# A change to a kernel

A Trainium2 kernel in raw Bass. Each change is traced through the code before it is run; then its result is given, and at the end why.

## The inputs

From the reference program:

~~~python
kernel_name = 'mk_decoder_preln_d1_seqx_r8_65db7a'
~~~

The reference program's inputs, by name, type and shape:

~~~text
x: float32 [16, 64, 512]
ctx_4096: float32 [16, 64, 512]
L0_attn_w_q: float32 [512, 4096]
L0_attn_w_k: float32 [512, 1024]
L0_attn_w_v: float32 [512, 1024]
L0_attn_w_o: float32 [4096, 512]
L0_attn_w_lq: float32 [512, 128]
L0_attn_w_lk: float32 [128, 4096]
L0_attn_w_lv: float32 [512, 4096]
L0_attn_w_lo: float32 [4096, 512]
L0_xattn_Wq: float32 [512, 64]
L0_xattn_Wk: float32 [512, 64]
L0_xattn_Wv: float32 [512, 64]
L0_xattn_Wo: float32 [64, 512]
L0_xattn_bo: float32 [64]
L0_xattn_g: float32 [1, 64, 1]
L0_ffn_w_gate: float32 [1376, 512]
L0_ffn_w_up: float32 [1376, 512]
L0_ffn_w_down: float32 [512, 1376]
L0_ffn_ri_in: int32 [512]
L0_ffn_ri_mid: int32 [1376]
~~~

## The kernel

This version passes the check below. Parts that the changes do not touch are left out, as marked.

~~~python
from contextlib import ExitStack
import numpy as np
import concourse.bass as bass
from concourse import mybir
P = 128
BATCH, SEQ, DM = 16, 64, 512
TOK = BATCH * SEQ
NT = TOK // P
KT = DM // P
HEADS, KVH, HD = 32, 8, 128
GROUP = HEADS // KVH
HB = 2 * GROUP
ITERS = HEADS // HB
SCALE = 1.0 / float(np.sqrt(HD))
WS = 64.0
# ... lines 16 to 19 left out
AX = mybir.AxisListType
F32 = mybir.dt.float32
F16 = mybir.dt.float16
I32 = mybir.dt.int32
# ... lines 24 to 42 left out
def row(ap):
    return ap.rearrange("p o n -> p (o n)")
class Chain:
    def __init__(self, engine, sem):
        self.engine, self.sem, self.base, self.n = engine, sem, 0, 0
    def link(self, instruction):
        self.mark(instruction)
        self.wait()
    def mark(self, instruction):
        self.n += 1
        instruction.then_inc(self.sem, 1)
    def wait(self):
        self.engine.wait_ge(self.sem, self.base + self.n)
    def enter(self, start, it, per_body):
        self.base, self.n = it * per_body + start, 0
def layernorm_stats(dve, chain, nc, X, st, mv, rs, loaded=None):
# ... lines 59 to 66 left out
def attention_phase(nc, X, const, const_in, x_loaded, x_in, w_q, w_k, w_v, w_o, w_lq, w_lk, w_lv, w_lo, sem):
    with ExitStack() as ctx:
        def sb(name, shape, dt=F32):
            return ctx.enter_context(nc.sbuf_tensor(name, shape, dt))
        def ps(name, shape, dt=F32):
            return ctx.enter_context(nc.psum_tensor(name, shape, dt))
# ... lines 73 to 82 left out
        NW = 2 * KT + 1
        w_raw = sb("w_raw", [P, 2, NW, P])
        w16 = sb("w16", [P, 2, 2, NW, P], F16)
# ... lines 86 to 115 left out
        dve_own, pool_own = sem("dve_own"), sem("pool_own")
# ... lines 117 to 140 left out
        def _(sp):
# ... lines 142 to 151 left out
            for t in range(NT):
                sp.dma_start(X[:, t, :], x_in[t * P:(t + 1) * P, :]).then_inc(x_loaded[t], 16)
# ... lines 154 to 178 left out
        def _(act):
            def hi_of(dst, src, scale=WS):
                return nc.scalar.activation(dst, src, ACT.Copy, scale=scale)
            def split_head(par, need, m):
                act.wait_ge(w_loaded[par], need)
                hi_of(w16[:, par, 0], w_raw[:, par]).then_inc(wt_hi, 1)
            act.dma_start(const[:, :], const_in[:, 0:C_COMMON]).then_inc(const_loaded, 16)
# ... lines 186 to 197 left out
            for c in range(2):
                act.wait_ge(lq_psum, c + 1)
                hi_of(LQ[:, 0, c * HALF:(c + 1) * HALF], OB[c][:, :], 1 / WS).then_inc(lq_hi, 1)
# ... lines 201 to 224 left out
            def body(it, last):
                for h in range(HB):
# ... lines 227 to 238 left out
                    nc.scalar.activation(s_sb[:, :, :], s_sb[:, :, :], ACT.Exp, scale=SCALE).then_inc(exp_done, 1)
# ... lines 240 to 249 left out
                    for j in range(4):
                        if j == 2 and not (last and h >= HB - 2):
                            act.wait_ge(w_loaded[h % 2], (it * (HB // 2) + h // 2 + 2) * 48)
                            hi_of(w16[:, h % 2, 0], w_raw[:, h % 2]).then_inc(wt_hi, 1)
# ... lines 254 to 270 left out
        def _(pool):
# ... lines 272 to 274 left out
            def rope(dst, src, ready):
# ... lines 276 to 280 left out
                nc.gpsimd.tensor_tensor(dst, gt[:, 0, :], gt[:, 1, :], ALU.add).then_inc(ready, 1)
# ... lines 282 to 297 left out
        def _(dve):
# ... lines 299 to 301 left out
            def rope(dst, src, ready):
# ... lines 303 to 307 left out
                own.wait()
# ... lines 309 to 315 left out
            for t in range(NT):
                if t >= 2:
                    dve.wait_ge(xt_psum, t - 1)
                nc.vector.tensor_scalar(xn[:, t % 2, :], X[:, t, :], mv[:, t, 0:1], rs[:, t:t + 1],
                                        ALU.subtract, ALU.mult).then_inc(xn_ready, 1)
# ... lines 321 to 324 left out
                if t == 5:
                    dve.wait_ge(wlq_hi, 1)
                    lo_of(wlq[:, 1], wlq_raw[:, :], wlq[:, 0], WS).then_inc(wlq_lo, 1)
# ... lines 328 to 331 left out
            lo_of(kv16[:, 1], kv_raw[:, :], kv16[:, 0], WS).then_inc(kv_lo, 1)
            for c in range(2):
                dve.wait_ge(lq_hi, c + 1)
                lo_of(LQ[:, 1, c * HALF:(c + 1) * HALF], OB[c][:, :],
                      LQ[:, 0, c * HALF:(c + 1) * HALF], 1 / WS).then_inc(lq_lo, 1)
            for par in range(2):
                dve.wait_ge(wt_hi, par + 1)
                lo_of(w16[:, par, 1], w_raw[:, par], w16[:, par, 0], WS).then_inc(wt_lo, 1)
# ... lines 340 to 346 left out
            PRO = own.n
            D_BODY = 4 * HB + 3 * HB + 3 * 2
            def body(it, last):
                own.enter(PRO, it, D_BODY)
                for h in range(HB):
# ... lines 352 to 357 left out
                    nc.vector.tensor_tensor(s_sb[:, :, :], s_sb[:, :, :],
                                            rmax[:, :].unsqueeze(2).to_broadcast([P, 2 * NT, SEQ]),
                                            ALU.subtract).then_inc(shifted, 1)
# ... lines 361 to 370 left out
                    if h % 4 in (1, 3):
# ... lines 372 to 374 left out
                        lo_of(o16[:, 1, c], o_raw[:, :], o16[:, 0, c], WS).then_inc(o_lo, 1)
                    if h % 4 == 2 and not (last and g == 1):
                        dve.wait_ge(kv_hi, it * 2 + g + 2)
                        lo_of(kv16[:, 1], kv_raw[:, :], kv16[:, 0], WS).then_inc(kv_lo, 1)
# ... lines 379 to 390 left out
                    for j in range(4):
                        if j == 2:
                            if not (last and h >= HB - 2):
                                dve.wait_ge(wt_hi, n + 3)
                                lo_of(w16[:, h % 2, 1], w_raw[:, h % 2], w16[:, h % 2, 0], WS).then_inc(wt_lo, 1)
# ... lines 396 to 399 left out
                    if h % 4 == 3:
                        for t in range(NT):
                            dve.wait_ge(b_full, it * B_BODY + b_base(h) + 4 + t + 1)
                            nc.vector.scalar_tensor_tensor(X[:, t, :], OB[t % 2][:, :], 1 / WS, X[:, t, :],
                                                           ALU.mult, ALU.add).then_inc(b_free, 1)
# ... lines 405 to 412 left out
        def _(pe):
# ... lines 414 to 519 left out
                            pe.wait_ge(b_free, it * B_BODY + b_base(h) + 4 + max(t, 1) + 1)
                            project(OB[t % 2][:, :], [
                                (lambda a, i=i: aT[:, a, i, t * P:(t + 1) * P],
                                 lambda b, i=i: o16[:, b, i, :]) for i in order]).then_inc(b_full, 1)
# ... lines 524 to 530 stand in the diff
        def ps(name, shape, dt=F32):
            return stack.enter_context(nc.psum_tensor(name, shape, dt))
        CH = SEQ
        XH, XD = 8, 64
        HID = XH * XD
        JT = HID // P
        NN = DM // P
# ... lines 538 to 545 left out
        ctx_raw = sb("x_ctx", [P, NT, DM])
# ... lines 547 to 549 left out
        w16 = sb("x_w16", [P, 2, 2, HID], F16)
# ... lines 551 to 563 left out
        qmax = sb("x_qmax", [P, NN, XH])
        qsum = sb("x_qsum", [P, 2, NN, XH])
        qs = sb("x_qs", [P, 2, NN, HID])
        qT = sb("x_qT", [P, JT, DM])
# ... lines 568 to 574 stand in the diff
        QB = [ps(f"x_QB{i}", [P, DM]) for i in range(2)]
        TB = [ps(f"x_TB{i}", [P, 4, P]) for i in range(2)]
        GB = ps("x_GB", [P, DM])
        YB = ps("x_YB", [P, DM])
        names = ("wqk_loaded wvo_loaded small_loaded own var_ready root_ready xn_ready xs_hi xs_lo cs_hi cs_lo "
# ... lines 580 to 582 left out
        s = {n: sem("x_" + n) for n in names}
        ct_loaded = [sem("x_ct_loaded0"), sem("x_ct_loaded1")]
        block = stack.enter_context(nc.Block())
        @block.sync
        def _(sp):
            sp.dma_start(w_raw[0:64, 0, :], WqT).then_inc(s["wqk_loaded"], 16)
            sp.dma_start(w_raw[64:128, 0, :], WqT).then_inc(s["wqk_loaded"], 16)
            sp.dma_start(w_raw[0:64, 1, :], WkT).then_inc(s["wqk_loaded"], 16)
            sp.dma_start(w_raw[64:128, 1, :], WkT).then_inc(s["wqk_loaded"], 16)
            for t in range(NT):
                sp.dma_start(ctx_raw[:, t, :], ctx_in[t * P:(t + 1) * P, :]).then_inc(ctx_loaded[t], 16)
                if t == 0:
                    sp.dma_start(wv_sb[:, :, :], Wv.rearrange("(h e) c -> e h c", e=XD)).then_inc(s["wvo_loaded"], 16)
                    sp.dma_start(wo_sb[:, :, :], WoT.rearrange("(h e) c -> e h c", e=XD)).then_inc(s["wvo_loaded"], 16)
            for r in range(2):
                sp.dma_start(bo_sb[64 * r:64 * r + 64, :], bo.rearrange("(c o) -> c o", o=1)).then_inc(s["small_loaded"], 16)
                sp.dma_start(g_raw[64 * r:64 * r + 64, :], gain.rearrange("a c o -> (a c) o")).then_inc(s["small_loaded"], 16)
            sp.dma_start(const_x[:, :], const_in[:, C_ONES:C_END]).then_inc(s["const2"], 16)
# ... lines 601 to 610 left out
        def _(act):
# ... lines 612 to 616 left out
            copy(w16[:, :, 0, :], w_raw[:, :, :], WS).then_inc(s["wqk_hi"], 1)
            def context_high(n):
                t, r = divmod(n, 2)
                c = slice(64 * r, 64 * r + 64)
                act.wait_ge(ctx_loaded[t], 32)
                copy(CS[c, n, :], ctx_raw[c, t, :]).then_inc(s["cs_hi"], 1)
# ... lines 623 to 626 left out
            def x_high(t):
                act.wait_ge(s["xn_ready"], t + 1)
                for r in range(2):
                    c = slice(64 * r, 64 * r + 64)
                    copy(row(XS[c, bass.ds(2 * t + r, 1), :]), xn[c, :]).then_inc(s["xs_hi"], 1)
# ... lines 632 to 637 left out
            def q_exp(n, par, half):
                act.wait_ge(s["q_free"], n * NN + 2 * half + 2 + 2)
                c = slice(2 * half, 2 * half + 2)
                nc.scalar.activation(qs[:, par, c, :], qs[:, par, c, :], ACT.Exp, scale=1 / WS)\
# ... lines 642 to 647 stand in the diff
                nc.scalar.activation(root[:, i, :], (KB[0], QB[0])[i][:, :], ACT.Sqrt).then_inc(s["ssroot_ready"], 1)
            def transposed(n, k, dst):
                act.wait_ge(s["t_full"], n * 8 + k + 1)
                copy(dst, TB[k % 2][:, :, :]).then_inc(s["t_free"], 1)
# ... lines 652 to 689 left out
        def _(pool):
            def norm(n, par, half):
                pool.wait_ge(s["qrec_ready"], n * 2 + half + 1)
                c = slice(2 * half, 2 * half + 2)
                v3 = qs[:, par, c, :].rearrange("p a (h d) -> p (a h) d", d=XD)
                r3 = qsum[:, par, c, :].rearrange("p a h -> p (a h)").unsqueeze(2).to_broadcast([P, 2 * XH, XD])
                nc.gpsimd.tensor_tensor(v3, v3, r3, ALU.mult).then_inc(s["q_normed"], 1)
            def context_low(n):
                t, r = divmod(n, 2)
                a, b = slice(64 * r, 64 * r + 64), slice(64 - 64 * r, 128 - 64 * r)
# ... lines 700 to 720 stand in the diff
            dve.sem_inc(s["q_free"], 2)
            dve.sem_inc(s["y_free"], 1)
            dve.sem_inc(s["mt_ready"], 1)
            dve.sem_inc(s["bc_free"], 2)
            ins = layernorm_stats(dve, own, nc, X, st, mv, rs)
            ins.then_inc(s["var_ready"], 1)
            dve.wait_ge(s["wqk_hi"], 1)
            nc.vector.scalar_tensor_tensor(w16[:, :, 1, :], w_raw[:, :, :], WS, w16[:, :, 0, :],
                                           ALU.mult, ALU.subtract).then_inc(s["wqk_lo"], 1)
# ... lines 730 to 733 left out
            def normed(t):
# ... lines 735 to 738 left out
                nc.vector.tensor_scalar(xn[:, :], row(X[:, bass.ds(t, 1), :]), mean, rs[:, bass.ds(t, 1)],
                                        ALU.subtract, ALU.mult).then_inc(s["xn_ready"], 1)
            def x_low(t):
                dve.wait_ge(s["xn_ready"], t + 1)
                for r in range(2):
                    a, b = slice(64 * r, 64 * r + 64), slice(64 - 64 * r, 128 - 64 * r)
                    dve.wait_ge(s["xs_hi"], 2 * t + r + 1)
                    nc.vector.tensor_tensor(row(XS[b, bass.ds(2 * t + r, 1), :]), xn[a, :],
                                            row(XS[a, bass.ds(2 * t + r, 1), :]), ALU.subtract).then_inc(s["xs_lo"], 1)
# ... lines 748 to 754 left out
            def q_shift(n, par, i):
# ... lines 756 to 758 left out
                nc.vector.tensor_tensor(qs[:, par, i, :].rearrange("p (h d) -> p h d", d=XD), v3,
                                        qmax[:, i, :].unsqueeze(2).to_broadcast([P, XH, XD]),
                                        ALU.subtract).then_inc(s["q_free"], 1)
            def q_sum(n, par, half):
# ... lines 763 to 767 left out
                nc.vector.reciprocal(r2, r2).then_inc(s["qrec_ready"], 1)
# ... lines 769 to 774 left out
            PRO = own.n
            BODY = 2 * (JT + NN + 2) + 2 * 2
            def read_y(it):
                dve.wait_ge(s["y_full"], it + 1)
                nc.vector.tensor_scalar(row(y[:, bass.ds(it, 1), :]), YB[:, :], bo_sb[:, :], None, ALU.add)\
                    .then_inc(s["y_free"], 1)
            def body(it, first, last):
                own.enter(PRO, it, BODY)
                for par in range(2):
# ... lines 784 to 811 left out
                    ins.then_inc(s["mt_ready"], 1)
# ... lines 813 to 821 left out
            def inverse_norm(i):
                dve.wait_ge(s["ssroot_ready"], i + 1)
                own.link(nc.vector.tensor_scalar(root[:, i, :], root[:, i, :], 1e-12, None, ALU.max))
                nc.vector.reciprocal(root[:, i, :], root[:, i, :]).then_inc(s["rec_ready"], 1)
# ... lines 826 to 835 left out
            own.wait()
        @block.tensor
        def _(pe):
            pe.wait_ge(s["wqk_lo"], 1)
            def k_proj(n, j):
                if j == 0:
                    pe.wait_ge(s["cs_lo"], n + 1)
# ... lines 843 to 876 left out
            def out_proj(n, par, it):
                pe.wait_ge(s["mt_ready"], n + 2)
# ... lines 879 to 884 left out
                if par == 1:
                    ins.then_inc(s["y_full"], 1)
# ... lines 887 to 897 left out
            def body(it, first, last):
                for par in range(2):
# ... lines 900 to 918 left out
                    else:
                        pe.wait_ge(s["const2"], 16)
                        pe.wait_ge(s["k_free"], BATCH * JT + 2)
                        pe.wait_ge(s["q_free"], BATCH * NN + 2)
# ... lines 923 to 926 left out
                    pe.wait_ge(s["mt_ready"], n + 1)
# ... lines 928 to 931 left out
                    pe.wait_ge(s["q_normed"], n * 2 + 2)
# ... lines 933 to 951 left out
FF = 1376
FT = -(-FF // P)
QB16 = 16
SPLIT = 128
FP8_MAX = 448.0
GSCALE = 448.0 * 6.0
TINY = 1e-8
ROUND = 1.5 * 2.0 ** 23
R4 = 1.5 * 2.0 ** 20
EXPONENT = 0x7F800000
RMAX = bass.bass_isa.ReduceOp.max
def rows_of(i):
    return min(P, FF - i * P)
def blocks(ap):
# ... lines 966 to 972 stand in the diff
        def ps(name, shape, dt=F32):
            return stack.enter_context(nc.psum_tensor(name, shape, dt))
# ... lines 975 to 995 stand in the diff
                                                     sem("p_q_ready"), sem("p_own"))
        hi_ready, lo_ready, id_ready = sem("p_hi_ready"), sem("p_lo_ready"), sem("p_id_ready")
        b_full, b_act, b_dve = sem("p_b_full"), sem("p_b_act"), sem("p_b_dve")
# ... lines 999 to 1012 stand in the diff
                return n, DM, [rows16[0:n, j % 4, a, :] for a in range(2)]
            o, c = DOWN[j - NR]
            w = min(512, FF - 512 * c)
            return P, w, [down16[:, a, o, 512 * c:512 * c + w] for a in range(2)]
        def stores_before(m, r, j):
            return len([1 for q in range(min(j, NR)) if ROWS[q][0] == m and q % 4 == r])
        def back_banks(b):
            m, i = BACK[b]
            n = rows_of(i)
            if m < 2:
                return BB[b % 4][:, :, :, 0:n], w16[:, m, :, :, i * P:i * P + n]
            return (BB[b % 4][0:n].rearrange("p a k c -> p a (k c)"), wd16[0:n, :, i, :])
# ... lines 1025 to 1039 stand in the diff
                    out=down[0:n, i, :], out_offset=None, in_=wdT[:, :],
                    in_offset=bass.IndirectOffsetOnAxis(ap=idx_mid[0:n, i:i + 1], axis=0)).then_inc(g_down, 16)
            def gather_halves(m, i):
                if i == 0:
                    for r in range(4):
                        pool.wait_ge(stored[m][r], 16 * stores_before(m, r, NR))
                    pool.wait_ge(a_full, (m + 1) * FT)
                n = rows_of(i)
                pool.indirect_dma_start(
                    out=halves[m][0:n, i].rearrange("p a k -> p (a k)"), out_offset=None, in_=scratch[m][:, :],
                    in_offset=bass.IndirectOffsetOnAxis(ap=idx_mid[0:n, i:i + 1], axis=0)).then_inc(g_mid[m], 16)
            for j in range(NQ):
                n, w, dst = shape_of(j)
                pool.wait_ge(hi_ready, j + 1)
                nc.gpsimd.tensor_tensor(dst[1], quant[0:n, j % RING, 0:w], dst[0], ALU.subtract).then_inc(lo_ready, 1)
# ... lines 1055 to 1060 left out
        def _(sp):
            for j, (m, i) in enumerate(ROWS):
                n = rows_of(i)
                sp.wait_ge(lo_ready, j + 1)
# ... lines 1065 to 1067 left out
        def _(pe):
            def back(b):
                m, i = BACK[b]
                n = rows_of(i)
# ... lines 1072 to 1081 stand in the diff
                    for k in range(KT):
                        if m < 2:
                            ins = nc.tensor.transpose(BB[b % 4][:, a, k, 0:n], halves[m][0:n, i, a, k * P:(k + 1) * P],
                                                      ident16[0:n, 0:n])
                        else:
                            ins = nc.tensor.transpose(BB[b % 4][0:n, a, k, :], down16[:, a, k, i * P:i * P + n],
                                                      ident16[:, :])
                ins.then_inc(b_full, 1)
            for j in range(NQ):
                if j >= 4:
                    pe.wait_ge(a_read, j - 3)
                if j < NR:
                    m, i = ROWS[j]
                    n = rows_of(i)
                    pe.wait_ge(g_in[m], 16 * KT)
# ... lines 1097 to 1099 left out
                else:
                    o, c = DOWN[j - NR]
                    pe.wait_ge(g_down, 16 * FT)
# ... lines 1103 to 1106 left out
                ins.then_inc(a_full, 1)
# ... lines 1108 to 1112 left out
        def _(act):
            nc.scalar.activation(ident16[:, :], ident, ACT.Copy).then_inc(id_ready, 1)
            def high(j):
                n, w, dst = shape_of(j)
                act.wait_ge(q_ready, j + 1)
# ... lines 1118 to 1120 left out
                nc.scalar.activation(dst[0], quant[0:n, j % RING, 0:w], ACT.Copy).then_inc(hi_ready, 1)
            def back(b):
                if b % 2 == 0:
                    bank, dst = back_banks(b)
                    act.wait_ge(b_full, b + 1)
                    nc.scalar.activation(dst, bank, ACT.Copy).then_inc(b_act, 1)
            for j in range(NQ):
                n, w, dst = shape_of(j)
                act.wait_ge(a_read, j + 1)
                r = ratio[0:n, j % RING, 0:w]
                nc.scalar.activation(r, r, ACT.Copy, scale=WS, bias=ROUND).then_inc(rounded, 1)
                if j >= 1:
                    high(j - 1)
                for b in back_after(j):
                    back(b)
            high(NQ - 1)
            for b in TAIL:
                back(b)
# ... lines 1139 to 1156 stand in the diff
                dve.wait_ge(rounded, j + 1)
# ... lines 1158 to 1179 stand in the diff
    own.link(nc.vector.tensor_scalar(m.bitcast(I32), y.bitcast(I32), EXPONENT, None, ALU.bitwise_and))
    own.link(nc.vector.tensor_scalar(m, m, 2.0 ** -6, R4, ALU.max, ALU.mult))
    own.link(nc.vector.tensor_tensor(y, y, m, ALU.add))
# ... lines 1183 to 1189 stand in the diff
        def ps(name, shape, dt=F32):
            return stack.enter_context(nc.psum_tensor(name, shape, dt))
        ident = const[:, C_ID:C_ID + P]
        NB = DM // QB16
        NBH = FF // QB16
        ON = (DM - SPLIT) // QB16
        OH = (FF - SPLIT) // QB16
        CW = 344
        NC = FF // CW
# ... lines 1199 to 1211 left out
        amax = sb("f_amax", [P, NB])
        scale = sb("f_scale", [P, NB])
        rec = sb("f_rec", [P, NB])
        xq = sb("f_xq", [P, DM])
        mm = sb("f_mm", [P, FF])
        m2 = sb("f_m2", [P, SPLIT])
# ... lines 1218 to 1224 stand in the diff
        h1 = sb("f_h1", [P, 1])
        hall = sb("f_hall", [P, 1])
        hfloor = sb("f_hfloor", [P, 1])
        gm = sb("f_gm", [P, 3])
        hs = sb("f_hs", [P, 3, NT, NBH])
        h_split = sb("f_h_split", [P, NT, SPLIT])
        o_amax = sb("f_o_amax", [P, 3, SPLIT // QB16])
# ... lines 1232 to 1245 stand in the diff
        def _(sp):
            sp.dma_start(ri_raw[:, :], ri_in.rearrange("(o n) -> o n", o=1).to_broadcast([P, DM])).then_inc(s["idx"], 16)
            sp.dma_start(iota[:, :], const_in[:, C_IOTA:C_IOTA + KT]).then_inc(s["const"], 16)
            with sp.Fori(0, NT) as t:
                sp.wait_ge(s["y_read"], t + 1)
                sp.dma_start(out[bass.ts(t, P), :], X[:, bass.ds(t, 1), :].rearrange("p o n -> p (o n)"))\
                    .then_inc(s["y_stored"], 16)
            sp.wait_ge(s["y_stored"], 16 * NT)
        @block.gpsimd
# ... lines 1255 to 1263 stand in the diff
                    .then_inc(s["y8_ready"], 1)
            def body(t, last):
                if not last:
                    over_scale(t + 1)
                pool.wait_ge(s["m_ready"], t + 1)
                h = row(H[:, bass.ds(t, 1), 0:WP])
                own.link(nc.gpsimd.tensor_tensor(h, h, mm[:, 0:WP], ALU.add))
                own.link(nc.gpsimd.tensor_tensor(h, h, mm[:, 0:WP], ALU.subtract))
                if t >= 1:
                    pool.wait_ge(s["ht_full"], t * 3)
                hb = H[:, bass.ds(t, 1), 0:WP].rearrange("p o (b e) -> p (o b) e", e=QB16)
                nc.gpsimd.tensor_tensor(blocks(hq[:, 0:WP]), hb,
# ... lines 1276 to 1282 stand in the diff
        def _(act):
            def copy(dst, src, scale=1.0):
                return nc.scalar.activation(dst, src, ACT.Copy, scale=scale)
            act.wait_ge(s["var_ready"], 1)
# ... lines 1287 to 1290 left out
            for t in range(NT):
                act.wait_ge(s["xp_full"], t + 1)
                copy(H[:, t, XP], GA[t % 2][:, :]).then_inc(s["xp_read"], 1)
# ... lines 1294 to 1296 left out
            def body(t, last):
                for c in range(NC):
                    if c == NC - 1 and not last:
                        high(t + 1)
                    act.wait_ge(s["gu_full"], t * NC + c + 1)
# ... lines 1302 to 1314 left out
        def _(dve):
# ... lines 1316 to 1320 left out
            dve.wait_ge(s["const"], 16)
# ... lines 1322 to 1324 left out
            own.wait()
            dve.wait_ge(s["root_ready"], 1)
            own.link(nc.vector.reciprocal(rs[:, :], rs[:, :]))
            for t in range(NT):
                if t >= 2:
                    dve.wait_ge(s["xt_full"], t - 1)
                nc.vector.tensor_scalar(xn[:, t % 2, :], X[:, t, :], mv[:, t, 0:1], rs[:, t:t + 1],
                                        ALU.subtract, ALU.mult).then_inc(s["xn_ready"], 1)
                dve.wait_ge(s["xn_ready"], t + 1)
                own.mark(nc.vector.tensor_reduce(gmax[:, t:t + 1], xn[:, t % 2, :], AX.X, ALU.max,
                                                 apply_absolute_value=True))
            own.wait()
            nc.vector.tensor_reduce(g1[:, :], gmax[:, :], AX.X, ALU.max).then_inc(s["gmax_ready"], 1)
# ... lines 1338 to 1340 left out
            def scales(dst_s, dst_r, amax_, floor_):
                own.link(nc.vector.tensor_scalar(dst_s, amax_, 1 / FP8_MAX, floor_, ALU.mult, ALU.max))
                own.link(nc.vector.reciprocal(dst_r, dst_s))
            def second(rest, floor_):
                nb = SPLIT // QB16
                own.link(nc.vector.tensor_reduce(o_amax[:, 0, :], blocks(rest), AX.X, ALU.max,
                                                 apply_absolute_value=True))
# ... lines 1348 to 1351 left out
            def a_lo(t):
                dve.wait_ge(s["a_hi"], t + 1)
                nc.vector.tensor_tensor(A16[:, 1, :, bass.ts(t, P)], TB[0][:, :, :], A16[:, 0, :, bass.ts(t, P)],
                                        ALU.subtract).then_inc(s["a_lo"], 1)
            def token_ratios(t):
                dve.wait_ge(s["xp_read"], t + 1)
                if not (type(t) is int and t == 0):
                    dve.wait_ge(s["at_full"], t)
                xb = H[:, bass.ds(t, 1), XP].rearrange("p o (b e) -> p (o b) e", e=QB16)
                own.link(nc.vector.tensor_reduce(amax[:, :], xb, AX.X, ALU.max, apply_absolute_value=True))
# ... lines 1362 to 1370 stand in the diff
                nc.vector.tensor_tensor(xq[:, DM - SPLIT:], xq[:, DM - SPLIT:], res[:, :], ALU.add)\
                    .then_inc(s["aq_ready"], 1)
            token_ratios(0)
            token_rounding()
# ... lines 1375 to 1381 stand in the diff
                                                        ALU.add, ALU.mult))
                ht = row(H[:, bass.ds(t, 1), c * CW:(c + 1) * CW])
                nc.vector.scalar_tensor_tensor(ht, gate[:, c % 2, :], 0.5 / WS / WS, UA[c % 2][:, 0:CW],
                                               ALU.mult, ALU.mult).then_inc(s["gu_free"], 1)
                if c % 2:
                    dve.wait_ge(s["gu_free"], t * NC + c + 3)
                    hb = H[:, bass.ds(t, 1), (c - 1) * CW:(c + 1) * CW]\
                        .rearrange("p o (b e) -> p (o b) e", e=QB16)
                    nc.vector.tensor_reduce(row(hmax[:, bass.ds(t, 1), (c - 1) * CW // QB16:(c + 1) * CW // QB16]),
                                            hb, AX.X, ALU.max, apply_absolute_value=True).then_inc(s["max_ready"], 1)
# ... lines 1392 to 1409 left out
            PRO1 = PRO + BODY * (NT - 1) + own.n
            own.enter(PRO1, 0, 0)
            dve.wait_ge(s["max_ready"], 2 * NT)
            nc.vector.tensor_reduce(h1[:, :], hmax[:, :, :], AX.XY, ALU.max).then_inc(s["hmax_ready"], 1)
            own.link(nc.vector.tensor_copy(h_split[:, :, :], H[:, :, FF - SPLIT:]))
            dve.wait_ge(s["hall_ready"], 1)
            own.link(nc.vector.tensor_scalar(gm[:, 0:1], hall[:, :], 1 / GSCALE, TINY, ALU.mult, ALU.max))
            own.link(nc.vector.tensor_scalar(hfloor[:, :], gm[:, 0:1], TINY, None, ALU.mult))
            own.link(nc.vector.reciprocal(gm[:, 1:2], gm[:, 0:1]))
            own.link(nc.vector.tensor_scalar(gm[:, 2:3], gm[:, 0:1], 1 / WS, None, ALU.mult))
# ... lines 1420 to 1426 stand in the diff
                xt = row(X[:, bass.ds(t, 1), :])
                nc.vector.scalar_tensor_tensor(xt, YB[:, :], gm[:, 2:3], xt, ALU.mult, ALU.add)\
                    .then_inc(s["y_read"], 1)
            def h_lo(t):
                for c in range(3):
                    dve.wait_ge(s["ht_hi"], t * 3 + c + 1)
                    for n, w, lo in transposed_parts(c):
                        ins = nc.vector.tensor_tensor(hT[0:n, 1, lo:lo + w, :], TB[c][0:n, lo - 4 * c:lo - 4 * c + w, :],
                                                      hT[0:n, 0, lo:lo + w, :], ALU.subtract)
# ... lines 1436 to 1451 stand in the diff
                own.link(nc.vector.tensor_tensor(hw, hw, mm[:, WP:], ALU.subtract))
                hsp = H[:, bass.ds(t, 1), FF - SPLIT:].rearrange("p o (b e) -> p (o b) e", e=QB16)
                own.link(nc.vector.tensor_tensor(blocks(res[:, :]), hsp, spread(row(hs[:, 0, bass.ds(t, 1), OH:]), P,
                                                                                SPLIT // QB16), ALU.mult))
                own.link(nc.vector.tensor_tensor(res[:, :], row(h_split[:, bass.ds(t, 1), :]), res[:, :], ALU.subtract))
# ... lines 1457 to 1459 left out
                hb = H[:, bass.ds(t, 1), WP:].rearrange("p o (b e) -> p (o b) e", e=QB16)
                own.link(nc.vector.tensor_tensor(blocks(hq[:, WP:]), hb,
                                                 spread(row(hs[:, 2, bass.ds(t, 1), WP // QB16:]), P, (FF - WP) // QB16),
                                                 ALU.mult))
# ... lines 1464 to 1469 stand in the diff
                quantise(t, 2)
            x_add(NT - 2)
            h_lo(NT - 1)
            x_add(NT - 1)
        @block.tensor
        def _(pe):
# ... lines 1476 to 1501 left out
            def gate_up(t, last):
                pe.wait_ge(s["a_lo"], t + 1)
                for c in range(NC):
                    pe.wait_ge(s["gu_free"], t * NC + c + 1)
# ... lines 1506 to 1518 left out
            def transpose_hidden(t):
                pe.wait_ge(s["hq_ready"], t + 1)
                pe.wait_ge(s["hp_ready"], t + 1)
# ... lines 1522 to 1526 left out
            def down_product(t, first):
                pe.wait_ge(s["ht_lo"], t * 3 + 3)
                if not first:
                    pe.wait_ge(s["y_read"], t)
# ... lines 1531 to 1535 left out
                ins.then_inc(s["y_full"], 1)
# ... lines 1537 to 1543 left out
def decoder_layer(nc, const_in, x_in, ctx_in, ctxT_in, w_q, w_k, w_v, w_o, w_lq, w_lk, w_lv, w_lo,
                  x_WqT, x_WkT, x_Wv, x_WoT, x_bo, x_g, w_gateT, w_upT, w_downT, ri_in, ri_in_cols, ri_mid_cols, ri_mid_last, out):
    scratch = [nc.dram_tensor(f"scratch{m}", (FF, 2 * DM), F16, kind="Internal").ap() for m in range(2)]
    with ExitStack() as ctx:
        def sem(name):
            return ctx.enter_context(nc.semaphore(name))
        tile_loaded = [sem(f"tile_loaded{t}") for t in range(NT)]
# ... lines 1551 to 1561 stand in the diff
    nc = bacc.Bacc("TRN2", target_bir_lowering=False, num_devices=1)
    arrays, args = {}, []
    def give(name, a):
        a = np.ascontiguousarray(a)
# ... lines 1566 to 1578 left out
    ri_in, ri_mid = np.asarray(inputs["L0_ffn_ri_in"]), np.asarray(inputs["L0_ffn_ri_mid"])
# ... lines 1580 to 1588 left out
~~~

## The check

Each version is built for the chip and then run in the instruction-level simulator with its race detector on. The run must end, and the outputs must be finite and agree with the reference within bounds. A version can fail by a data race, a semaphore race, a deadlock, NaN or inf, wrong values, a read of memory that it has not written, or a refusal by the build. The simulator fills memory that was never written with NaN and refuses most reads of bytes that still belong to an earlier tile.

## Change 1, to the kernel above

~~~diff
--- before.py
+++ after.py
@@ -524,7 +524,7 @@
             with pe.Fori(0, ITERS - 1) as it:
                 body(it, False)
             body(ITERS - 1, True)
-def cross_phase(nc, X, const, const_in, ctx_loaded, ctx_in, ctxT_in, WqT, WkT, Wv, WoT, bo, gain, sem):
+def cross_phase(nc, X, const, const_in, early, ctx_loaded, ctx_in, ctxT_in, WqT, WkT, Wv, WoT, bo, gain, sem):
     with ExitStack() as stack:
         def sb(name, shape, dt=F32):
             return stack.enter_context(nc.sbuf_tensor(name, shape, dt))
@@ -568,7 +568,7 @@
         GT = sb("x_GT", [64, HID])
         MT = sb("x_MT", [P, JT, CH])
         y = sb("x_y", [P, NT, DM])
-        sq = sb("x_sq", [P, NT, DM])
+        sq = ctx_raw
         root = sb("x_root", [P, 2, DM])
         scaled = sb("x_scaled", [P, 2, DM])
         KB = [ps(f"x_KB{i}", [P, DM]) for i in range(2)]
@@ -642,6 +642,7 @@
                     .then_inc(s["q_exp"], 1)
             def square(t):
                 act.wait_ge(s["y_free"], t + 2)
+                act.wait_ge(s["cs_lo"], BATCH)
                 nc.scalar.activation(sq[:, t, :], y[:, t, :], ACT.Square).then_inc(s["sq_ready"], 1)
             def root_of(i):
                 act.wait_ge(s["ss_full"], 4 * i + 4)
@@ -700,21 +701,27 @@
                 pool.wait_ge(s["cs_hi"], n + 1)
                 nc.gpsimd.tensor_tensor(CS[b, n, :], ctx_raw[a, t, :], CS[a, n, :], ALU.subtract).then_inc(s["cs_lo"], 1)
                 pool.wait_ge(s["cs_lo"], n + 1)
-            context_low(0)
-            context_low(1)
+            for n in range(2):
+                context_low(n)
             norm(0, 0, 0)
             norm(0, 0, 1)
             pool.wait_ge(s["q_normed"], 2)
-            for n in range(2, BATCH):
-                context_low(n)
+            context_low(2)
+            context_low(3)
+            for i in range(4):
+                norm(1 + i // 2, 1 - i // 2, i % 2)
+                pool.wait_ge(s["q_normed"], 3 + i)
+                for n in range(3 * i + 4, 3 * i + 7):
+                    context_low(n)
             def body(it, last):
                 for par in range(2):
                     if not (last and par == 1):
                         norm(it * 2 + par + 1, 1 - par, 0)
                         norm(it * 2 + par + 1, 1 - par, 1)
-            with pool.Fori(0, NT - 1) as it:
+            with pool.Fori(1, NT - 1) as it:
                 body(it, False)
             body(NT - 1, True)
+            early(pool)
         @block.vector
         def _(dve):
             own = Chain(dve, s["own"])
@@ -966,7 +973,17 @@
     return ap.rearrange("p (b e) -> p b e", e=QB16)
 def spread(scales, parts, n):
     return scales.unsqueeze(2).to_broadcast([parts, n, QB16])
-def weight_phase(nc, const, w16, wd16, wT, wdT, scratch, ri_in_cols, ri_mid_cols, ri_mid_last, sem):
+def start_gathers(pool, gathered, idx_in, idx_mid, idx_loaded, g_in, wT, ri_in_cols, ri_mid_cols, ri_mid_last):
+    pool.dma_start(idx_in[:, :], ri_in_cols).then_inc(idx_loaded, 16)
+    pool.dma_start(idx_mid[:, 0:FT - 1], ri_mid_cols).then_inc(idx_loaded, 16)
+    pool.dma_start(idx_mid[0:rows_of(FT - 1), FT - 1:FT], ri_mid_last).then_inc(idx_loaded, 16)
+    pool.wait_ge(idx_loaded, 48)
+    for m in range(2):
+        for k in range(KT):
+            pool.indirect_dma_start(
+                out=gathered[:, m, k * FF:(k + 1) * FF], out_offset=None, in_=wT[m][:, :],
+                in_offset=bass.IndirectOffsetOnAxis(ap=idx_in[:, k:k + 1], axis=0)).then_inc(g_in[m], 16)
+def weight_phase(nc, const, w16, wd16, gathered, idx_mid, g_in, wdT, scratch, sem):
     with ExitStack() as stack:
         def sb(name, shape, dt=F32):
             return stack.enter_context(nc.sbuf_tensor(name, shape, dt))
@@ -975,21 +992,18 @@
         RING = 3
         ident = const[:, C_ID:C_ID + P]
         ident16 = sb("p_ident16", [P, P], F16)
-        idx_in = sb("p_idx_in", [P, KT], I32)
-        idx_mid = sb("p_idx_mid", [P, FT], I32)
-        gathered = sb("p_gathered", [P, 2, FT * DM])
         halves = [gathered[:, m, :].bitcast(F16).rearrange("p (i a k) -> p i a k", i=FT, a=2) for m in range(2)]
         down = sb("p_down", [P, FT, DM])
         down16 = sb("p_down16", [P, 2, KT, FF], F16)
         amax = sb("p_amax", [P, 2, 32])
-        scale = sb("p_scale", [P, 2, 32])
+        scale = sb("p_scale", [P, RING, 32])
         rec = sb("p_rec", [P, 2, 32])
         ratio = sb("p_ratio", [P, RING, DM])
         quant = sb("p_quant", [P, RING, DM])
         rows16 = sb("p_rows16", [P, 4, 2, DM], F16)
         AB = [ps(f"p_AB{i}", [P, DM]) for i in range(4)]
         BB = [ps(f"p_BB{i}", [P, 2, KT, P], F16) for i in range(4)]
-        idx_loaded, g_in, g_down = sem("p_idx_loaded"), [sem("p_g_in0"), sem("p_g_in1")], sem("p_g_down")
+        g_down = sem("p_g_down")
         stored = [[sem(f"p_stored{m}{r}") for r in range(4)] for m in range(2)]
         g_mid = [sem("p_g_mid0"), sem("p_g_mid1")]
         a_full, a_read, rounded, q_ready, own_sem = (sem("p_a_full"), sem("p_a_read"), sem("p_rounded"),
@@ -999,14 +1013,14 @@
         ROWS = [(m, i) for m in range(2) for i in range(FT)]
         DOWN = [(o, c) for c in range(3) for o in range(KT)]
         NR, NQ = len(ROWS), len(ROWS) + len(DOWN)
-        BACK = [(0, i) for i in range(FT)] + [(m, i) for i in range(FT) for m in (2, 1)]
+        BACK = ([(0, i) for i in range(FT)] + [(2, i) for i in range(8)] +
+                [(m, i) for i in range(8, FT) for m in (2, 1)] + [(1, i) for i in range(8)])
         BACK_FROM = NR + 5
         def back_after(j):
             if j < BACK_FROM:
                 return range(0)
-            return range(min(2 * (j - BACK_FROM), FT), min(2 * (j - BACK_FROM) + 2, FT))
-        assert back_after(NQ - 1).stop == FT
-        TAIL = range(FT, len(BACK))
+            return range(2 * (j - BACK_FROM), 2 * (j - BACK_FROM) + 2)
+        TAIL = range(back_after(NQ - 1).stop, len(BACK))
         def shape_of(j):
             if j < NR:
                 n = rows_of(ROWS[j][1])
@@ -1025,15 +1039,6 @@
         block = stack.enter_context(nc.Block())
         @block.gpsimd
         def _(pool):
-            pool.dma_start(idx_in[:, :], ri_in_cols).then_inc(idx_loaded, 16)
-            pool.dma_start(idx_mid[:, 0:FT - 1], ri_mid_cols).then_inc(idx_loaded, 16)
-            pool.dma_start(idx_mid[0:rows_of(FT - 1), FT - 1:FT], ri_mid_last).then_inc(idx_loaded, 16)
-            pool.wait_ge(idx_loaded, 48)
-            for m in range(2):
-                for k in range(KT):
-                    pool.indirect_dma_start(
-                        out=gathered[:, m, k * FF:(k + 1) * FF], out_offset=None, in_=wT[m][:, :],
-                        in_offset=bass.IndirectOffsetOnAxis(ap=idx_in[:, k:k + 1], axis=0)).then_inc(g_in[m], 16)
             for i in range(FT):
                 n = rows_of(i)
                 pool.indirect_dma_start(
@@ -1072,10 +1077,10 @@
                 if b == 0:
                     pe.wait_ge(id_ready, 1)
                     pe.wait_ge(g_mid[0], 16 * FT)
-                if m == 1 and i == 0:
+                if m == 1:
                     pe.wait_ge(g_mid[1], 16 * FT)
-                if m == 2 and i == 0:
-                    pe.wait_ge(lo_ready, NQ)
+                if m == 2:
+                    pe.wait_ge(lo_ready, NR + KT * (i // 4 + 1))
                 if b >= 4:
                     pe.wait_ge(b_dve if b % 2 else b_act, (b - 4) // 2 + 1)
                 for a in range(2):
@@ -1139,18 +1144,28 @@
         @block.vector
         def _(dve):
             own = Chain(dve, own_sem)
+            def largest(j):
+                n, w, dst = shape_of(j)
+                dve.wait_ge(a_full, j + 1)
+                own.mark(nc.vector.tensor_reduce(amax[0:n, j % 2, 0:w // QB16], blocks(AB[j % 4][0:n, 0:w]), AX.X,
+                                                 ALU.max, apply_absolute_value=True))
+            def scales(j):
+                n, w, dst = shape_of(j)
+                nb = w // QB16
+                dve.wait_ge(own_sem, 3 * j + 1)
+                own.mark(nc.vector.tensor_scalar(scale[0:n, j % RING, 0:nb], amax[0:n, j % 2, 0:nb], WS / 7.0,
+                                                 WS * TINY, ALU.mult, ALU.max))
+            def reciprocals(j):
+                n, w, dst = shape_of(j)
+                nb = w // QB16
+                dve.wait_ge(own_sem, 3 * j + 2)
+                own.mark(nc.vector.reciprocal(rec[0:n, j % 2, 0:nb], scale[0:n, j % RING, 0:nb]))
             def ratios(j):
                 n, w, dst = shape_of(j)
                 nb = w // QB16
-                bank = blocks(AB[j % 4][0:n, 0:w])
-                dve.wait_ge(a_full, j + 1)
-                own.link(nc.vector.tensor_reduce(amax[0:n, j % 2, 0:nb], bank, AX.X, ALU.max,
-                                                 apply_absolute_value=True))
-                own.link(nc.vector.tensor_scalar(scale[0:n, j % 2, 0:nb], amax[0:n, j % 2, 0:nb], WS / 7.0, WS * TINY,
-                                                 ALU.mult, ALU.max))
-                own.link(nc.vector.reciprocal(rec[0:n, j % 2, 0:nb], scale[0:n, j % 2, 0:nb]))
-                nc.vector.tensor_tensor(blocks(ratio[0:n, j % RING, 0:w]), bank, spread(rec[0:n, j % 2, 0:nb], n, nb),
-                                        ALU.mult).then_inc(a_read, 1)
+                dve.wait_ge(own_sem, 3 * j + 3)
+                nc.vector.tensor_tensor(blocks(ratio[0:n, j % RING, 0:w]), blocks(AB[j % 4][0:n, 0:w]),
+                                        spread(rec[0:n, j % 2, 0:nb], n, nb), ALU.mult).then_inc(a_read, 1)
             def products(j):
                 n, w, dst = shape_of(j)
                 nb = w // QB16
@@ -1158,22 +1173,32 @@
                 if j >= RING:
                     dve.wait_ge(lo_ready, j - RING + 1)
                 nc.vector.scalar_tensor_tensor(blocks(quant[0:n, j % RING, 0:w]), blocks(ratio[0:n, j % RING, 0:w]),
-                                               ROUND, spread(scale[0:n, j % 2, 0:nb], n, nb),
+                                               ROUND, spread(scale[0:n, j % RING, 0:nb], n, nb),
                                                ALU.subtract, ALU.mult).then_inc(q_ready, 1)
             def back(b):
                 if b % 2:
                     bank, dst = back_banks(b)
                     dve.wait_ge(b_full, b + 1)
                     nc.vector.tensor_copy(dst, bank).then_inc(b_dve, 1)
-            for j in range(NQ):
-                if j >= 3:
-                    dve.wait_ge(q_ready, j - 1)
-                ratios(j)
-                if j >= 1:
-                    products(j - 1)
-                for b in back_after(j):
-                    back(b)
-            products(NQ - 1)
+            for j in range(NQ + 2):
+                if j < NQ:
+                    largest(j)
+                if 1 <= j <= NQ:
+                    if j >= 4:
+                        dve.wait_ge(q_ready, j - 3)
+                    ratios(j - 1)
+                if j < NQ:
+                    if j >= 3:
+                        dve.wait_ge(q_ready, j - 2)
+                    scales(j)
+                if j >= 2:
+                    products(j - 2)
+                if j < NQ:
+                    if j >= 2:
+                        dve.wait_ge(a_read, j - 1)
+                    reciprocals(j)
+                    for b in back_after(j):
+                        back(b)
             for b in TAIL:
                 back(b)
 def round_fp8(nc, own, y, m):
@@ -1183,7 +1208,7 @@
     own.link(nc.vector.tensor_tensor(y, y, m, ALU.subtract))
 def transposed_parts(c):
         return [(P, 4, 4 * c)] if c < 2 else [(P, FT - 9, 8), (rows_of(FT - 1), 1, FT - 1)]
-def feed_forward_phase(nc, X, const, const_in, w16, wd16, ri_in, out, sem):
+def feed_forward_phase(nc, X, const, const_in, space, w16, wd16, ri_in, out, sem):
     with ExitStack() as stack:
         def sb(name, shape, dt=F32):
             return stack.enter_context(nc.sbuf_tensor(name, shape, dt))
@@ -1218,7 +1243,7 @@
         A16 = sb("f_A16", [P, 2, KT, TOK], F16)
         th = sb("f_th", [P, 2, CW])
         gate = sb("f_gate", [P, 2, CW])
-        H = sb("f_H", [P, NT, FF])
+        H = space.rearrange("p m n -> p (m n)")[:, 0:NT * FF].rearrange("p (t n) -> p t n", t=NT)
         xT = [H[:, t, 0:DM].rearrange("p (k c) -> p k c", c=P) for t in range(NT)]
         XP = slice(DM, 2 * DM)
         hmax = sb("f_hmax", [P, NT, NBH])
@@ -1232,14 +1257,14 @@
         res = sb("f_res", [P, SPLIT])
         hq = sb("f_hq", [P, FF])
         hT = sb("f_hT", [P, 2, FT, P], F16)
-        WP = 32 * QB16
+        WP = 42 * QB16
         TB = [ps(f"f_TB{i}", [P, 4, P]) for i in range(3)]
         GA = [ps(f"f_GA{i}", [P, DM]) for i in range(2)]
         UA = [ps(f"f_UA{i}", [P, DM]) for i in range(2)]
         YB = ps("f_YB", [P, DM])
         names = ("idx const own var_ready root_ready xn_ready xt_full xt_ready xp_full xp_read gmax_ready gall_ready "
                  "aq_ready at_full a_hi a_lo gu_full th_ready gu_free hmax_ready hall_ready hq_ready ht_full ht_hi "
-                 "ht_lo y_full y_read y_stored max_ready scales_ready y8_ready m_ready hp_ready pool_own").split()
+                 "ht_lo y_full y_read y_stored max_ready scales_ready y8_ready m_ready mt_ready xq_rounded hp_ready pool_own").split()
         s = {n: sem("f_" + n) for n in names}
         block = stack.enter_context(nc.Block())
         @block.sync
@@ -1255,9 +1280,15 @@
         def _(pool):
             pool.wait_ge(s["gmax_ready"], 1)
             nc.gpsimd.partition_all_reduce(gall[:, :], g1[:, :], P, RMAX).then_inc(s["gall_ready"], 1)
+            own = Chain(pool, s["pool_own"])
+            for t in range(NT):
+                pool.wait_ge(s["mt_ready"], t + 1)
+                own.link(nc.gpsimd.tensor_tensor(xq[:, :], xq[:, :], mm[:, 0:DM], ALU.add))
+                own.link(nc.gpsimd.tensor_tensor(xq[:, :], xq[:, :], mm[:, 0:DM], ALU.subtract))
+                nc.gpsimd.tensor_tensor(blocks(xq[:, :]), blocks(xq[:, :]), spread(scale[:, :], P, NB), ALU.mult)\
+                    .then_inc(s["xq_rounded"], 1)
             pool.wait_ge(s["hmax_ready"], 1)
             nc.gpsimd.partition_all_reduce(hall[:, :], h1[:, :], P, RMAX).then_inc(s["hall_ready"], 1)
-            own = Chain(pool, s["pool_own"])
             def over_scale(t):
                 hb = H[:, bass.ds(t, 1), :].rearrange("p o (b e) -> p (o b) e", e=QB16)
                 nc.gpsimd.tensor_tensor(hb, hb, spread(row(hs[:, 1, bass.ds(t, 1), :]), P, NBH), ALU.mult)\
@@ -1276,7 +1307,6 @@
                                         spread(row(hs[:, 2, bass.ds(t, 1), 0:WP // QB16]), P, WP // QB16),
                                         ALU.mult).then_inc(s["hp_ready"], 1)
             pool.wait_ge(s["scales_ready"], 1)
-            over_scale(0)
             for t in range(NT):
                 body(t, t == NT - 1)
         @block.scalar
@@ -1362,9 +1392,12 @@
                 scales(scale[:, :], rec[:, :], amax[:, :], floor[:, :])
                 own.link(nc.vector.tensor_tensor(blocks(xq[:, :]), xb, spread(rec[:, :], P, NB), ALU.mult))
             def token_rounding():
-                round_fp8(nc, own, xq[:, :], mm[:, 0:DM])
+                own.link(nc.vector.tensor_scalar(mm[:, 0:DM].bitcast(I32), xq[:, :].bitcast(I32), EXPONENT, None,
+                                                 ALU.bitwise_and))
+                nc.vector.tensor_scalar(mm[:, 0:DM], mm[:, 0:DM], 2.0 ** -6, R4, ALU.max, ALU.mult)\
+                    .then_inc(s["mt_ready"], 1)
             def token_products(t):
-                own.link(nc.vector.tensor_tensor(blocks(xq[:, :]), blocks(xq[:, :]), spread(scale[:, :], P, NB), ALU.mult))
+                dve.wait_ge(s["xq_rounded"], t + 1)
                 own.link(nc.vector.tensor_tensor(res[:, :], row(H[:, bass.ds(t, 1), 2 * DM - SPLIT:2 * DM]),
                                                  xq[:, DM - SPLIT:], ALU.subtract))
                 second(res[:, :], floor[:, :])
@@ -1375,7 +1408,7 @@
             token_products(0)
             a_lo(0)
             PRO = own.n
-            BODY = 4 + 4 + 2 + 9 + NC
+            BODY = 4 + 1 + 1 + 9 + NC
             def hidden(t, c):
                 dve.wait_ge(s["th_ready"], t * NC + c + 1)
                 own.link(nc.vector.scalar_tensor_tensor(gate[:, c % 2, :], th[:, c % 2, :], 1.0, GA[c % 2][:, 0:CW],
@@ -1420,7 +1453,6 @@
             scales(hs[:, 0], hs[:, 1], hmax[:, :, :], hfloor[:, :])
             nc.vector.tensor_scalar(hs[:, 2], hs[:, 0], gm[:, 1:2], None, ALU.mult).then_inc(s["scales_ready"], 1)
             dve.wait_ge(s["scales_ready"], 1)
-            PRO2 = PRO1 + own.n
             BODY2 = 1 + 2 + 1 + 1 + 9 + 1
             def x_add(t):
                 dve.wait_ge(s["y_full"], t + 1)
@@ -1436,16 +1468,17 @@
                     ins.then_inc(s["ht_lo"], 1)
             def quantise(t, before):
                 own.enter(PRO2, t, BODY2)
+                if before >= 1:
+                    dve.wait_ge(s["y8_ready"], t)
+                    dve.wait_ge(s["hp_ready"], t)
+                h = row(H[:, bass.ds(t, 1), :])
+                own.mark(nc.vector.tensor_scalar(mm[:, :].bitcast(I32), h.bitcast(I32), EXPONENT, None, ALU.bitwise_and))
                 if before >= 2:
                     x_add(t - 2)
-                dve.wait_ge(s["y8_ready"], t + 1)
-                if before >= 1:
-                    dve.wait_ge(s["hp_ready"], t)
-                h = row(H[:, bass.ds(t, 1), :])
-                own.link(nc.vector.tensor_scalar(mm[:, :].bitcast(I32), h.bitcast(I32), EXPONENT, None, ALU.bitwise_and))
-                nc.vector.tensor_scalar(mm[:, :], mm[:, :], 2.0 ** -6, R4, ALU.max, ALU.mult).then_inc(s["m_ready"], 1)
                 if before >= 1:
                     h_lo(t - 1)
+                own.wait()
+                nc.vector.tensor_scalar(mm[:, :], mm[:, :], 2.0 ** -6, R4, ALU.max, ALU.mult).then_inc(s["m_ready"], 1)
                 dve.wait_ge(s["m_ready"], t + 1)
                 hw = row(H[:, bass.ds(t, 1), WP:])
                 own.link(nc.vector.tensor_tensor(hw, hw, mm[:, WP:], ALU.add))
@@ -1464,6 +1497,9 @@
                 nc.vector.scalar_tensor_tensor(hq[:, FF - SPLIT:], res[:, :], gm[:, 1:2], hq[:, FF - SPLIT:],
                                                ALU.mult, ALU.add).then_inc(s["hq_ready"], 1)
                 assert own.n == BODY2, (own.n, BODY2)
+            h0 = H[:, 0, :]
+            own.link(nc.vector.tensor_tensor(blocks(h0), blocks(h0), spread(hs[:, 1, 0, :], P, NBH), ALU.mult))
+            PRO2 = PRO1 + own.n
             quantise(0, 0)
             quantise(1, 1)
             with dve.Fori(2, NT) as t:
@@ -1551,11 +1587,19 @@
         X = ctx.enter_context(nc.sbuf_tensor("X", [P, NT, DM], F32))
         const = ctx.enter_context(nc.sbuf_tensor("const", [P, C_COMMON], F32))
         attention_phase(nc, X, const, const_in, tile_loaded, x_in, w_q, w_k, w_v, w_o, w_lq, w_lk, w_lv, w_lo, sem)
-        cross_phase(nc, X, const, const_in, tile_loaded, ctx_in, ctxT_in, x_WqT, x_WkT, x_Wv, x_WoT, x_bo, x_g, sem)
+        idx_in = ctx.enter_context(nc.sbuf_tensor("p_idx_in", [P, KT], I32))
+        idx_mid = ctx.enter_context(nc.sbuf_tensor("p_idx_mid", [P, FT], I32))
+        gathered = ctx.enter_context(nc.sbuf_tensor("p_gathered", [P, 2, FT * DM], F32))
+        idx_loaded, g_in = sem("p_idx_loaded"), [sem("p_g_in0"), sem("p_g_in1")]
+        def early(pool):
+            start_gathers(pool, gathered, idx_in, idx_mid, idx_loaded, g_in, (w_gateT, w_upT),
+                          ri_in_cols, ri_mid_cols, ri_mid_last)
+        cross_phase(nc, X, const, const_in, early, tile_loaded, ctx_in, ctxT_in, x_WqT, x_WkT, x_Wv, x_WoT,
+                    x_bo, x_g, sem)
         w16 = ctx.enter_context(nc.sbuf_tensor("w16_ffn", [P, 2, 2, KT, FF], F16))
         wd16 = ctx.enter_context(nc.sbuf_tensor("wd16_ffn", [P, 2, FT, DM], F16))
-        weight_phase(nc, const, w16, wd16, (w_gateT, w_upT), w_downT, scratch, ri_in_cols, ri_mid_cols, ri_mid_last, sem)
-        feed_forward_phase(nc, X, const, const_in, w16, wd16, ri_in, out, sem)
+        weight_phase(nc, const, w16, wd16, gathered, idx_mid, g_in, w_downT, scratch, sem)
+        feed_forward_phase(nc, X, const, const_in, gathered[:, :, :], w16, wd16, ri_in, out, sem)
 def kernel(**inputs):
     import concourse.bacc as bacc
     from concourse.bass_utils import run_bass_kernel_spmd
~~~

### Trace

1. Hunks in order.
- `cross_phase` takes `early`. `sq` becomes `ctx_raw` [P, NT, DM], and `square` gains `act.wait_ge(s["cs_lo"], BATCH)`.
- The cross pool interleaves `context_low` with `norm`, its `Fori` starts at 1, and it ends with `early(pool)`.
- `start_gathers` now holds the index loads and gate/up gathers. `idx_in`, `idx_mid`, `gathered`, `idx_loaded` and `g_in` move to the outer scope.
- The weight phase gives `scale` RING slots, reorders `BACK`, `back_after` and `TAIL`, changes two PE waits, and pipelines DVE as largest/scales/reciprocals/ratios/products.
- Feed forward: `H` becomes a view of `gathered`, `WP` becomes 672, and there are new semaphores `mt_ready` and `xq_rounded`. Pool finishes token rounding, DVE scales tile 0, and `quantise` is reordered. `BODY` and `PRO2` change.

2. `sq = ctx_raw`. The readers printed are `context_high` (Activation) and `context_low` (pool, ends in `cs_lo`). Each `context_low(n)` waits `cs_hi` n+1 and increments `cs_lo`, so 16 means all sixteen reads of both kinds are complete. The DMA writes were waited for through `ctx_loaded[t]` at 32. The write in `square` is therefore ordered after every printed access. Any other `ctx_raw` reader would be in omitted lines.

3. Can that wait starve? Pool does contexts 0, 1, norm(0), contexts 2, 3. Then i=0: norm(1,1,0), contexts 4–6. i=1: norm(1,1,1), 7–9. i=2: norm(2,0,0), 10–12. i=3: norm(2,0,1), 13–15. These norms are exactly the old `body(0)`, so `Fori(1, NT-1)` continues correctly, and `q_normed` 3+i matches the two from norm(0).
The old order put all contexts before norm(1), so `context_high(15)` cannot depend on norm(1). `square(0)` needs `y_free` 2, hence `y_full` 1, hence the n=1 output. `cs_lo` 16 needs only norm(2), whose inputs are prepared in trip 0. The Activation call sites are omitted; nothing printed puts `square(0)` ahead of `q_exp(2)`. PE has `cs_lo` 4 before norm(1), enough for `k_proj` through n=3.

4. Early gathers. Pool waits `idx_loaded` 48 before using the indices. `gathered` is allocated before the cross tensors and stays live, so no later tensor shares its bytes. PE waits `g_in[m]` 16*KT before reading, and `gather_halves` waits `a_full` (m+1)*FT before overwriting. `idx_mid` was awaited by pool itself. KT*FF = 5504 fits in 5632.

5. Space. Cross gains 45056 bytes for `gathered`, plus small indices, and loses 16384 for `sq`. Many cross tensors are omitted, so the total cannot be formed; a build refusal remains possible. Feed forward swaps 44032 for 45056.

6. DVE weight pipeline, marks per j: largest 3j+1, scales 3j+2, reciprocals 3j+3. Ratios and products add nothing to `own_sem`, so the explicit waits 3j+1, 3j+2, 3j+3 agree.
Slot reuse:
- `amax[j%2]` was read by scales(j-2), passed when ratios(j-2) waited at trip j-1.
- `scale[j%3]` was last read by products(j-3), and the wait is `q_ready` j-2.
- `rec[j%2]` was read by ratios(j-2), and the wait is `a_read` j-1.
- `ratio[(j-1)%3]` was read by products(j-4), and the wait is `q_ready` j-3; at j=4 that is 1, product 0.
Trip 34 does ratios(33) and products(32); trip 35 does products(33). All 34 are covered. Bank `AB[j%4]` is freed by `a_read` as before.

7. Backs. NR=22, NQ=34, BACK_FROM=27. Trips 27..33 give b 0..13, so `TAIL` is 14..32, and `BACK` has 11+8+6+8=33 entries. `DOWN` runs o inside c, so column block c=i//4 is complete at `lo_ready` 22+4(c+1): 26, 30, 34. b=11 is (2,0) and reads columns 0–127, covered by 26; i=8..10 use 34. `lo_ready` implies `hi_ready`, so both halves of `down16` are written. `m == 1` waits for all of `g_mid[1]` each time.

8. Can the later products deadlock the backs? At trip 27 DVE blocks on b=1; PE needs `id_ready` and `g_mid[0]` but no `b_act` or `b_dve`, since b<4. Products reach 25, so `hi_ready` can reach 26 and pool can pass j=25. The trigger position of `gather_halves` is omitted; it needs only `lo_ready` 11 for m=0.
At trip 29, PE's b=4 needs `b_act` 1, Activation's j=27 step: `a_read` 28 from trip 28, and high(26) from products(26), also trip 28. At trip 33, b=12 needs back(8) at Activation j=31, which needs trip 32. Each dependency points to an earlier DVE trip, so this closes apart from the omitted trigger.

9. `H` view: 2*5632 = 11264 holds 8*1376 = 11008, and the shape is the same. The `g_mid` waits precede PE's reads of those bytes, and the phase ends before `H` is written.

10. Token rounding. Pool does add, subtract and scale multiply on SBUF fp32, all legal there. DVE raises `mt_ready` after the mask and clamp, then waits `xq_rounded` t+1 before touching `xq`, so `mm`, `scale` and `xq` are rewritten only after pool's last read. PE is covered through `aq_ready`. Links: ratios 4, rounding 1, products 1, second 9 and NC agree with `BODY`. Pool handles 8 tokens before waiting `hmax_ready`, which DVE raises after all tokens. No cycle.

11. Tile 0. DVE waits `scales_ready`, links the multiply of `H[:, 0, :]` (86 blocks, `hs` written), then sets `PRO2`. `over_scale` now runs for 1..7, so tile t is the t-th `y8_ready` increment; `quantise(t)` waits t. Tile 0 needs none, and pool's read waits `m_ready` 1.

12. `quantise`: the mask overwrites `mm` after `hp_ready` t, pool's last read for t-1; DVE's own reads were linked. `own.wait()` follows the mark before the clamp. `h_lo(t-1)` now precedes `m_ready`; it needs transposes of t-1, which need `hq_ready` and `hp_ready` at t, both already reachable. `x_add(t-2)` needs `y_full` t-1, fed by `ht_lo` from trip t-1. Links: 1+2+2+9+1 = 15, equal to `BODY2`. `WP` 672 leaves 704 = 44 blocks and lies below 1248.

13. Weighing: no printed line yields a fault. The riskiest new access is `square` writing over `ctx_raw`, closed by `act.wait_ge(s["cs_lo"], BATCH)`. What remains uncertain is the cross space and the omitted gather trigger, ranked in that order. The forecast is a pass.

Verdict before the run: it passes the check (chance of passing: 80 in 100).

### Result

The version passed the check.

## Why change 1 passed

A near version failed with a semaphore race:

~~~text
SemaphoreRace: DVE (I-11305) waits for semaphore $243 f_y8_ready >= 1, which can be met by DVE (I-11303) (incremented it to 1) and also by Pool (I-10801) (incremented it to 2): on hardware the wait may pass after either.
~~~

From that version to this one:

~~~diff
--- before.py
+++ after.py
@@ -1454,5 +1454,4 @@
             nc.vector.tensor_scalar(hs[:, 2], hs[:, 0], gm[:, 1:2], None, ALU.mult).then_inc(s["scales_ready"], 1)
             dve.wait_ge(s["scales_ready"], 1)
-            PRO2 = PRO1 + own.n
             BODY2 = 1 + 2 + 1 + 1 + 9 + 1
             def x_add(t):
@@ -1470,6 +1469,6 @@
             def quantise(t, before):
                 own.enter(PRO2, t, BODY2)
-                dve.wait_ge(s["y8_ready"], t + 1)
                 if before >= 1:
+                    dve.wait_ge(s["y8_ready"], t)
                     dve.wait_ge(s["hp_ready"], t)
                 h = row(H[:, bass.ds(t, 1), :])
@@ -1500,6 +1499,6 @@
                 assert own.n == BODY2, (own.n, BODY2)
             h0 = H[:, 0, :]
-            nc.vector.tensor_tensor(blocks(h0), blocks(h0), spread(hs[:, 1, 0, :], P, NBH), ALU.mult)\
-                .then_inc(s["y8_ready"], 1)
+            own.link(nc.vector.tensor_tensor(blocks(h0), blocks(h0), spread(hs[:, 1, 0, :], P, NBH), ALU.mult))
+            PRO2 = PRO1 + own.n
             quantise(0, 0)
             quantise(1, 1)
~~~

The easiest place to break was tile 0's scaling, which this change moves from Pool to DVE while Pool keeps `over_scale` for tiles 1 to 7. Pool's `body(0)` calls `over_scale(1)` right after `scales_ready`, and nothing orders that against DVE's multiply of `H[:, 0, :]`.

In the near version that multiply ended in `.then_inc(s["y8_ready"], 1)` and `quantise(0, 0)` waited `y8_ready` at 1. The message says DVE I-11303 or Pool I-10801 can meet that wait. These are likely the multiply and `over_scale(1)`. If Pool came first, the mask could read tile 0 before its scaling had finished; no run shows those values.

Here `own.link(nc.vector.tensor_tensor(blocks(h0), blocks(h0), ...` puts tile 0 on DVE's own semaphore, which Pool does not raise in the printed code. `y8_ready` then has Pool as its only printed incrementer: `over_scale(t)` makes the t-th increment, and `dve.wait_ge(s["y8_ready"], t)` under `before >= 1` asks for exactly that.

The extra link raises `own.n`, so `PRO2 = PRO1 + own.n` now follows it. Each `quantise` still adds 15, equal to `BODY2`. The deciding rule, that an increment which a wait does not count but which could meet it instead must be ordered after that wait or after the increments it counts, fits the message.

On a chip. No chip run of this version is shown, and a pass in the simulator leaves that open.

The trace in hindsight. Step 11 decided it: tile 0 is linked before `PRO2`, `over_scale` runs for 1 to 7, and `quantise(t)` waits t. It did not ask whether a shared `y8_ready` could race, which is what the near version shows; step 13 ranked `square` over `ctx_raw` as riskiest instead.

Recounted: `own_sem` marks 3j+1 to 3j+3, 33 `BACK` entries with `TAIL` from 14, and 15 links per `quantise` all hold.

Steps 3 and 8 rested on left-out lines (the Activation call sites and the `gather_halves` trigger), and step 5 on a space total that could not be formed. The pass settles those doubts for the build and simulator only.

To carry over. When one tile of a loop moves to another engine, check for the semaphore it used to raise that each increment a wait does not count is ordered after that wait or after the increments it counts, then recount the waits and the chain base (here `y8_ready` t and `PRO2`).
